# A change to a kernel

A Trainium2 kernel in Tile. Each change is traced through the code before it is run; then its result is given, and at the end why.

## The inputs

From the reference program:

~~~python
kernel_name = 'mk_decoder_postln_d1_seqx_r4_9b2fac'
~~~

The reference program's inputs, by name, type and shape:

~~~text
x: float32 [4, 512, 512]
ctx_1024: float32 [4, 512, 256]
L0_attn_Wc: float32 [512, 256]
L0_attn_bc: float32 [256]
L0_attn_Wq: float32 [256, 256]
L0_attn_bq: float32 [256]
L0_attn_Wk: float32 [256, 256]
L0_attn_bk: float32 [256]
L0_attn_Wv: float32 [256, 256]
L0_attn_bv: float32 [256]
L0_attn_rel_bias: float32 [257]
L0_attn_Wd: float32 [256, 512]
L0_attn_bd: float32 [512]
L0_xattn_in_proj_w: float32 [512, 256]
L0_xattn_conv_w: float32 [512, 4]
L0_xattn_conv_b: float32 [512]
L0_xattn_x_proj_w: float32 [48, 512]
L0_xattn_dt_proj_w: float32 [512, 16]
L0_xattn_dt_proj_b: float32 [512]
L0_xattn_A_log: float32 [512, 16]
L0_xattn_D: float32 [512]
L0_ffn_W_g: float32 [2048, 512]
L0_ffn_W_u: float32 [2048, 512]
L0_ffn_W_d: float32 [512, 2048]
~~~

## The kernel

This version passes the check below. Lines that stand in the diff are not repeated here, as marked.

~~~python
from contextlib import ExitStack
import concourse.bass as bass
import concourse.tile as tile
from concourse import mybir
from concourse.bass import ts
# ... lines 6 to 12 stand in the diff
P = 128
B = 4
# ... lines 15 to 21 stand in the diff
DM = 256
DI = 512
NE = DI // P
# ... lines 25 to 33 stand in the diff
@with_exitstack
def decoder_layer_kernel(
# ... lines 36 to 41 stand in the diff
    relb: bass.AP,
    wc: bass.AP,
    wq: bass.AP,
    wk: bass.AP,
    wv: bass.AP,
    wd: bass.AP,
    inT: bass.AP,
    xpT: bass.AP,
    dtT: bass.AP,
    wgT: bass.AP,
    wuT: bass.AP,
    wdT: bass.AP,
    out: bass.AP,
# ... lines 55 to 70 stand in the diff
    make_identity(nc, ident)
    identb = keep.tile([P, P], BF16, tag="identb", name="identb")
    nc.vector.tensor_copy(identb, ident)
    ones = keep.tile([P, P], F32, tag="ones", name="ones")
    nc.gpsimd.memset(ones, 1.0)
# ... lines 76 to 87 stand in the diff
        nc.scalar.activation(rs, rs, AF.Sqrt)
        nc.vector.reciprocal(rs, rs)
# ... lines 90 to 162 stand in the diff
                row[:, :HC].rearrange("p (h d) -> p h d", d=DH),
# ... lines 164 to 187 stand in the diff
            nc.vector.tensor_reduce(top, sc, AX.X, ALU.max)
            nc.gpsimd.tensor_tensor(sc, sc, top.unsqueeze(2).to_broadcast([P, HEADS, P]), ALU.subtract)
# ... lines 190 to 201 stand in the diff
            den = small.tile([P, HEADS, 1], F32, tag="den", name=f"den_{n}")
# ... lines 203 to 420 stand in the diff
    from concourse.bass_utils import run_bass_kernel_spmd
    a = {k: np.asarray(v) for k, v in inputs.items()}
    def at(name):
        return a["L0_attn_" + name]
    def xa(name):
        return a["L0_xattn_" + name]
    def columns(v, n):
        return v.reshape(-1, P, n).transpose(1, 0, 2).reshape(P, -1)
    vectors = [
        (at("bc"), 1),
        (at("bq"), 1),
        (at("bk"), 1),
        (xa("conv_w"), DC),
        (xa("conv_b"), 1),
        (xa("dt_proj_b"), 1),
        (xa("D"), 1),
        (xa("A_log"), DS),
    ]
# ... lines 439 to 444 stand in the diff
        "relb": at("rel_bias")[pos[None, :] - pos[:, None] + P],
        "wc": at("Wc"),
        "wq": at("Wq"),
        "wk": at("Wk"),
        "wv": at("Wv"),
        "wd": at("Wd"),
        "inT": xa("in_proj_w").T,
        "xpT": xa("x_proj_w").T,
        "dtT": xa("dt_proj_w").T,
        "wgT": a["L0_ffn_W_g"].T,
        "wuT": a["L0_ffn_W_u"].T,
        "wdT": a["L0_ffn_W_d"].T,
    }
    arrays = {f"in_{k}_dram": np.ascontiguousarray(v) for k, v in arrays.items()}
    nc = bacc.Bacc("TRN2", target_bir_lowering=False, num_devices=1)
    args = [
        nc.dram_tensor(k, v.shape, mybir.dt.from_np(v.dtype), kind="ExternalInput").ap() for k, v in arrays.items()
    ]
    args.append(nc.dram_tensor("out_0_dram", (B * S, H), F32, kind="ExternalOutput").ap())
    with tile.TileContext(nc) as tc:
        decoder_layer_kernel(tc, *args)
    r = run_bass_kernel_spmd(nc, [arrays], core_ids=[0])
    return r.results[0]["out_0_dram"].reshape(B, S, H)
~~~

## The check

Each version is built for the chip and then run in the instruction-level simulator with its race detector on. The run must end, and the outputs must be finite and agree with the reference within bounds. A version can fail by a data race, a semaphore race, a deadlock, NaN or inf, wrong values, a read of memory that it has not written, or a refusal by the build. The simulator fills memory that was never written with NaN and refuses most reads of bytes that still belong to an earlier tile. Tile gives a tile its slot at its first write; tiles of one tag take their slots in the order in which the code first writes them, while other ready work may be reordered; a deadlock over slots is found when the kernel is built.

## Change 1, to the kernel above

~~~diff
--- before.py
+++ after.py
@@ -6,7 +6,9 @@
 from concourse.masks import make_identity
 from concourse._compat import with_exitstack
 F32 = mybir.dt.float32
+F32R = mybir.dt.float32r
 BF16 = mybir.dt.bfloat16
+F8 = mybir.dt.float8e4
 AF = mybir.ActivationFunctionType
 ALU = mybir.AluOpType
 AX = mybir.AxisListType
@@ -15,7 +17,9 @@
 S = 512
 H = 512
 NT = S // P
+NC = H // P
 HC = 256
+NM = HC // P
 HEADS = 16
 DH = 16
 HPC = P // DH
@@ -25,9 +29,10 @@
 DS = 16
 DC = 4
 DR = 16
-NG = 2
+XD = DR + 2 * DS
 FF = 2048
 NF = FF // P
+HS = S // 2
 ROUND = 1.5 * 2.0**23
 C_BC, C_BQ, C_BK, C_CW, C_CB, C_DTB, C_D, C_AL = 0, 2, 4, 6, 22, 26, 30, 34
 N_COLS = 98
@@ -36,6 +41,7 @@
     ctx: ExitStack,
     tc: tile.TileContext,
     x: bass.AP,
+    xT: bass.AP,
     hidT: bass.AP,
     cols: bass.AP,
     rows: bass.AP,
@@ -55,16 +61,11 @@
 ):
     nc = tc.nc
     keep = ctx.enter_context(tc.tile_pool(name="keep", bufs=1, side="left"))
-    small = ctx.enter_context(tc.tile_pool(name="small", bufs=3, side="left"))
+    small = ctx.enter_context(tc.tile_pool(name="small", bufs=4, side="left"))
     psum = ctx.enter_context(tc.tile_pool(name="psum", bufs=4, space=bass.MemoryType.PSUM))
     dram = ctx.enter_context(tc.tile_pool(name="dram", bufs=2, space=bass.MemoryType.DRAM))
-    def bank(tag, name, dtype=F32):
-        return psum.tile([P, 512], dtype, tag=tag, name=name)
-    xs = [[keep.tile([P, H], F32, tag=f"x{b}_{t}", name=f"x{b}_{t}") for t in range(NT)] for b in range(B)]
-    def load_x(b):
-        for t in range(NT):
-            nc.sync.dma_start(out=xs[b][t], in_=x[ts(b * NT + t, P), :])
-    load_x(0)
+    def bank(name, dtype=F32):
+        return psum.tile([P, 512], dtype, tag="mm", name=name)
     col = keep.tile([P, N_COLS], F32, tag="col", name="col")
     nc.scalar.dma_start(out=col, in_=cols)
     ident = keep.tile([P, P], F32, tag="ident", name="ident")
@@ -76,12 +77,16 @@
     a_neg = keep.tile([P, NE * DS], F32, tag="a_neg", name="a_neg")
     nc.scalar.activation(a_neg, col[:, C_AL : C_AL + NE * DS], AF.Exp)
     nc.vector.tensor_scalar_mul(a_neg, a_neg, -1.0)
-    def moments(tiles, eps, what):
-        n = len(tiles)
+    bq_s = keep.tile([P, NM], F32, tag="bq_s", name="bq_s")
+    nc.vector.tensor_scalar_mul(bq_s, col[:, C_BQ : C_BQ + NM], DH**-0.5)
+    def col_at(c0, e):
+        return col[:, c0 + e : c0 + e + 1]
+    def moments(v, eps, what):
+        n = v.shape[1]
         mv = small.tile([P, n, 2], F32, tag="mv", name=f"mv_{what}")
-        for i, v in enumerate(tiles):
+        for i in range(n):
             st = small.tile([P, 6], F32, tag="st", name=f"st_{what}_{i}")
-            nc.vector.bn_stats(st, v)
+            nc.vector.bn_stats(st, v[:, i, :])
             nc.vector.bn_aggr(mv[:, i, :], st)
         rs = small.tile([P, n], F32, tag="rs", name=f"rs_{what}")
         nc.vector.tensor_scalar_add(rs, mv[:, :, 1], eps)
@@ -90,73 +95,186 @@
         return mv, rs
     def normalize(dst, src, mv, rs, i):
         nc.vector.tensor_scalar(dst, src, mv[:, i, 0:1], rs[:, i : i + 1], ALU.subtract, ALU.mult)
-    ssm_stack = ExitStack()
-    mw = ssm_stack.enter_context(tc.tile_pool(name="mw", bufs=1, side="right"))
-    mp = ssm_stack.enter_context(tc.tile_pool(name="mp", bufs=2, side="right"))
+    mw = ctx.enter_context(tc.tile_pool(name="mw", bufs=1, side="right"))
+    mp = ctx.enter_context(tc.tile_pool(name="mp", bufs=2, side="right"))
+    in_s = mw.tile([P, DM // P, DI], F32, tag="in_s", name="in_s")
+    nc.sync.dma_start(out=in_s, in_=inT.rearrange("(c p) n -> p c n", p=P))
+    xp_s = mw.tile([P, NE, XD], F32, tag="xp_s", name="xp_s")
+    nc.sync.dma_start(out=xp_s, in_=xpT.rearrange("(c p) n -> p c n", p=P))
+    dt_s = mw.tile([DR, DI], F32, tag="dt_s", name="dt_s")
+    nc.sync.dma_start(out=dt_s, in_=dtT)
+    x1d = [dram.tile([P, NT, H], F32, tag=f"x1d{b}", name=f"x1d{b}", bufs=1) for b in range(B)]
+    ssm_state = {}
+    def ssm_inputs(b):
+        hT = mp.tile([P, DM // P, S], F32, tag="ex", name=f"hT{b}", bufs=1)
+        nc.sync.dma_start(out=hT, in_=hidT[b].rearrange("(c p) n -> p c n", p=P))
+        u = mp.tile([P, NE, S], F32, tag="u", name=f"u{b}", bufs=1)
+        xz = mp.tile([P, NE, DC - 1 + S], F32, tag="ln", name=f"xz{b}", bufs=1)
+        nc.gpsimd.memset(xz[:, :, : DC - 1], 0.0)
+        for e in range(NE):
+            pi = bank(f"in_ps{b}_{e}")
+            for c in range(DM // P):
+                nc.tensor.matmul(
+                    pi, lhsT=in_s[:, c, ts(e, P)], rhs=hT[:, c, :], start=(c == 0), stop=(c == DM // P - 1)
+                )
+            nc.scalar.copy(xz[:, e, DC - 1 :], pi)
+            w0 = C_CW + e * DC
+            nc.scalar.activation(
+                u[:, e, :], pi, AF.Identity, scale=col[:, w0 + DC - 1 : w0 + DC], bias=col_at(C_CB, e)
+            )
+            for k in range(DC - 1):
+                nc.vector.scalar_tensor_tensor(
+                    u[:, e, :], xz[:, e, k : k + S], col[:, w0 + k : w0 + k + 1], u[:, e, :], ALU.mult, ALU.add
+                )
+            yield
+        nc.scalar.activation(u, u, AF.Silu)
+        px = bank(f"xd_ps{b}")
+        for e in range(NE):
+            nc.tensor.matmul(px[:XD, :], lhsT=xp_s[:, e, :], rhs=u[:, e, :], start=(e == 0), stop=(e == NE - 1))
+        xd = mp.tile([XD, S], F32, tag="xd", name=f"xd{b}", bufs=1)
+        nc.scalar.copy(xd, px[:XD, :])
+        bd_ = dram.tile([DS, S], F32, tag="bcd", name=f"bcd{b}")
+        nc.sync.dma_start(out=bd_, in_=xd[DR : DR + DS, :])
+        pt = bank(f"xdT_ps{b}")
+        for t in range(NT):
+            nc.tensor.transpose(pt[:, t * XD : (t + 1) * XD], xd[:, ts(t, P)], ident[:XD, :XD])
+        xdT = mp.tile([P, NT, XD], F32, tag="xdT", name=f"xdT{b}")
+        nc.scalar.copy(xdT.rearrange("p t k -> p (t k)"), pt[:, : NT * XD])
+        yield
+        ex = mp.tile([P, NE, S], F32, tag="ex", name=f"ex{b}", bufs=1)
+        ln = mp.tile([P, NE, S], F32, tag="ln", name=f"ln{b}", bufs=1)
+        delta = mp.tile([P, NE, S], F32, tag="delta", name=f"delta{b}")
+        for e in range(NE):
+            pd = bank(f"dt_ps{b}_{e}")
+            nc.tensor.matmul(pd, lhsT=dt_s[:, ts(e, P)], rhs=xd[:DR, :], start=True, stop=True)
+            nc.scalar.activation(ex[:, e, :], pd, AF.Abs, bias=col_at(C_DTB, e))
+            nc.vector.tensor_scalar(delta[:, e, :], pd, col_at(C_DTB, e), 0.0, ALU.add, ALU.max)
+        nc.scalar.activation(ex, ex, AF.Exp, scale=-1.0)
+        nc.scalar.activation(ln, ex, AF.Ln, bias=1.0)
+        yield
+        du = mp.tile([P, NE, S], F32, tag="du", name=f"du{b}")
+        for e in range(NE):
+            nc.gpsimd.tensor_tensor(delta[:, e, :], delta[:, e, :], ln[:, e, :], ALU.add)
+            nc.gpsimd.tensor_scalar(ln[:, e, :], ex[:, e, :], 1.0, -1.0, ALU.add, ALU.add)
+            nc.gpsimd.tensor_tensor(ln[:, e, :], ex[:, e, :], ln[:, e, :], ALU.subtract)
+            nc.gpsimd.tensor_tensor(delta[:, e, :], delta[:, e, :], ln[:, e, :], ALU.add)
+            nc.gpsimd.tensor_tensor(du[:, e, :], delta[:, e, :], u[:, e, :], ALU.mult)
+            nc.scalar.activation(u[:, e, :], u[:, e, :], AF.Copy, scale=col_at(C_D, e))
+            yield
+        acc = mp.tile([P, NT, DI], F32, tag="acc", name=f"acc{b}")
+        for t in range(NT):
+            pt = bank(f"DuT_ps{b}_{t}")
+            for e in range(NE):
+                nc.tensor.transpose(pt[:, ts(e, P)], u[:, e, ts(t, P)], ident)
+            nc.scalar.copy(acc[:, t, :], pt)
+        ssm_state[b] = (delta, du, acc, xdT, bd_)
+        yield
+    def ssm_steps(b):
+        delta, du, acc, xdT, bd_ = ssm_state[b]
+        for n in range(DS):
+            bb = mp.tile([P, S], F32, tag="bb", name=f"bb{b}_{n}", bufs=3)
+            nc.sync.dma_start(out=bb, in_=bd_[n : n + 1, :].to_broadcast([P, S]))
+            sts = []
+            for g in range(NE // 2):
+                st = mp.tile([P, 2, S], F32, tag="state", name=f"state{b}_{n}_{g}", bufs=5)
+                nc.gpsimd.tensor_tensor(
+                    st, du[:, 2 * g : 2 * g + 2, :], bb.unsqueeze(1).to_broadcast([P, 2, S]), ALU.mult
+                )
+                for j in range(2):
+                    e = 2 * g + j
+                    da = psum.tile([P, S], F32, tag="da", name=f"da{b}_{n}_{e}", bufs=2)
+                    a = e * DS + n
+                    nc.scalar.activation(da, delta[:, e, :], AF.Exp, scale=a_neg[:, a : a + 1])
+                    nc.vector.tensor_tensor_scan(st[:, j, :], da, st[:, j, :], 0.0, ALU.mult, ALU.add)
+                    sts.append(st[:, j, :])
+            for t in range(NT):
+                pt = psum.tile([P, DI], F32, tag="sT", name=f"sT{b}_{n}_{t}", bufs=2)
+                for e in range(NE):
+                    nc.tensor.transpose(pt[:, ts(e, P)], sts[e][:, ts(t, P)], ident)
+                nc.vector.scalar_tensor_tensor(
+                    acc[:, t, :],
+                    pt,
+                    xdT[:, t, DR + DS + n : DR + DS + n + 1],
+                    acc[:, t, :],
+                    ALU.mult,
+                    ALU.add,
+                )
+            yield
+    def ssm_gate(b, xs):
+        acc = ssm_state[b][2]
+        nc.sync.dma_start(out=xs, in_=x1d[b])
+        z = mp.tile([P, NE, S], F32, tag="ln", name=f"z{b}", bufs=1)
+        nc.scalar.activation(z, xs, AF.Silu)
+        for t in range(NT):
+            pt = bank(f"zT_ps{b}_{t}")
+            for e in range(NE):
+                nc.tensor.transpose(pt[:, ts(e, P)], z[:, e, ts(t, P)], ident)
+            nc.vector.tensor_tensor(acc[:, t, :], acc[:, t, :], pt, ALU.mult)
+            nc.gpsimd.tensor_tensor(xs[:, t, :], xs[:, t, :], acc[:, t, :], ALU.add)
+        mv, rs2 = moments(xs, 1e-5, f"m{b}")
+        for t in range(NT):
+            normalize(xs[:, t, :], xs[:, t, :], mv, rs2, t)
     attn_stack = ExitStack()
-    aw = attn_stack.enter_context(tc.tile_pool(name="aw", bufs=1, side="left"))
-    ap = attn_stack.enter_context(tc.tile_pool(name="ap", bufs=2, side="left"))
-    wc_s = aw.tile([P, H // P, HC], F32, tag="wc", name="wc_s")
-    nc.scalar.dma_start(out=wc_s, in_=wc.rearrange("(c p) n -> p c n", p=P))
-    wqkv = []
-    for name, w in (("q", wq), ("k", wk), ("v", wv)):
-        w_s = aw.tile([P, HC // P, HC], F32, tag=f"w{name}", name=f"w{name}_s")
-        nc.scalar.dma_start(out=w_s, in_=w.rearrange("(c p) n -> p c n", p=P))
-        wqkv.append(w_s)
-    wq_s, wk_s, wv_s = wqkv
-    wd_s = aw.tile([P, HC // P, H], F32, tag="wd", name="wd_s")
-    nc.scalar.dma_start(out=wd_s, in_=wd.rearrange("(c p) n -> p c n", p=P))
-    row = aw.tile([P, HC + H], F32, tag="row", name="row")
-    nc.scalar.dma_start(out=row, in_=rows.to_broadcast([P, HC + H]))
-    bias = aw.tile([P, P], F32, tag="bias", name="bias")
-    nc.scalar.dma_start(out=bias, in_=relb)
-    own = aw.tile([P, HPC], F32, tag="own", name="own")
-    nc.gpsimd.memset(own, 1.0)
-    nc.gpsimd.affine_select(
-        out=own, in_=own, pattern=[[-DH, HPC]], compare_op=ALU.is_ge, fill=0.0, base=0, channel_multiplier=1
-    )
-    nc.gpsimd.affine_select(
-        out=own, in_=own, pattern=[[DH, HPC]], compare_op=ALU.is_ge, fill=0.0, base=DH - 1, channel_multiplier=-1
-    )
-    def attention(b):
-        xT = aw.tile([P, H // P, S], F32, tag="xT", name=f"xT{b}")
-        for c in range(H // P):
-            pt = bank("mm", f"xT_ps{b}_{c}")
-            for t in range(NT):
-                nc.tensor.transpose(pt[:, ts(t, P)], xs[b][t][:, ts(c, P)], ident)
-            nc.scalar.copy(xT[:, c, :], pt)
-        for t in range(NT):
-            nc.gpsimd.tensor_tensor(xs[b][t], xs[b][t], row[:, HC:], ALU.add)
-        cT = aw.tile([P, HC // P, S], F32, tag="cT", name=f"cT{b}")
-        for m in range(HC // P):
-            pc = bank("mm", f"c_ps{b}_{m}")
-            for c in range(H // P):
-                nc.tensor.matmul(
-                    pc, lhsT=wc_s[:, c, ts(m, P)], rhs=xT[:, c, :], start=(c == 0), stop=(c == H // P - 1)
-                )
-            nc.vector.tensor_scalar_add(cT[:, m, :], pc, col[:, C_BC + m : C_BC + m + 1])
-        qT = aw.tile([P, HC // P, S], F32, tag="qT", name=f"qT{b}")
-        kT = aw.tile([P, HC // P, S], F32, tag="kT", name=f"kT{b}")
-        for dst, w_s, c0, scale in ((qT, wq_s, C_BQ, DH**-0.5), (kT, wk_s, C_BK, 1.0)):
-            for m in range(HC // P):
-                pq = bank("mm", f"qk_ps{b}_{c0}_{m}")
-                for c in range(HC // P):
+    def attn_setup():
+        aw = attn_stack.enter_context(tc.tile_pool(name="aw", bufs=1, side="left"))
+        ap = attn_stack.enter_context(tc.tile_pool(name="ap", bufs=2, side="left"))
+        ws = {}
+        ws["c"] = aw.tile([P, NC, HC], F32, tag="wc", name="wc_s")
+        nc.scalar.dma_start(out=ws["c"], in_=wc.rearrange("(c p) n -> p c n", p=P))
+        for name, w in (("q", wq), ("k", wk), ("v", wv)):
+            ws[name] = aw.tile([P, NM, HC], F32, tag=f"w{name}", name=f"w{name}_s")
+            nc.scalar.dma_start(out=ws[name], in_=w.rearrange("(c p) n -> p c n", p=P))
+        ws["d"] = aw.tile([P, NM, H], F32, tag="wd", name="wd_s")
+        nc.scalar.dma_start(out=ws["d"], in_=wd.rearrange("(c p) n -> p c n", p=P))
+        ws["row"] = aw.tile([P, HC + H], F32, tag="row", name="row")
+        nc.scalar.dma_start(out=ws["row"], in_=rows.to_broadcast([P, HC + H]))
+        ws["bias"] = aw.tile([P, P], F32, tag="bias", name="bias")
+        nc.scalar.dma_start(out=ws["bias"], in_=relb)
+        own = aw.tile([P, HPC], F32, tag="own", name="own")
+        nc.gpsimd.memset(own, 1.0)
+        nc.gpsimd.affine_select(
+            out=own, in_=own, pattern=[[-DH, HPC]], compare_op=ALU.is_ge, fill=0.0, base=0, channel_multiplier=1
+        )
+        nc.gpsimd.affine_select(
+            out=own, in_=own, pattern=[[DH, HPC]], compare_op=ALU.is_ge, fill=0.0, base=DH - 1, channel_multiplier=-1
+        )
+        ws["own"] = own
+        return aw, ap, ws
+    def attention(b, aw, ap, ws):
+        xt = aw.tile([P, NC, S], F32, tag="xT", name=f"xT{b}")
+        nc.sync.dma_start(out=xt, in_=xT[b].rearrange("(c p) n -> p c n", p=P))
+        xs = aw.tile([P, NT, H], F32, tag="xa", name=f"xa{b}")
+        nc.sync.dma_start(out=xs, in_=x[b * S : (b + 1) * S, :].rearrange("(t p) n -> p t n", p=P))
+        row = ws["row"]
+        cT = aw.tile([P, NM, S], F32, tag="cT", name=f"cT{b}")
+        for m in range(NM):
+            pc = bank(f"c_ps{b}_{m}")
+            for c in range(NC):
+                nc.tensor.matmul(pc, lhsT=ws["c"][:, c, ts(m, P)], rhs=xt[:, c, :], start=(c == 0), stop=(c == NC - 1))
+            nc.scalar.activation(cT[:, m, :], pc, AF.Identity, bias=col_at(C_BC, m))
+        yield
+        qT = aw.tile([P, NM, S], F32, tag="qT", name=f"qT{b}")
+        kT = aw.tile([P, NM, S], F32, tag="kT", name=f"kT{b}")
+        for dst, w_s, bcol, scale in (
+            (qT, ws["q"], bq_s, DH**-0.5),
+            (kT, ws["k"], col[:, C_BK : C_BK + NM], 1.0),
+        ):
+            for m in range(NM):
+                pq = bank(f"{dst.name}_ps_{m}")
+                for c in range(NM):
                     nc.tensor.matmul(
-                        pq, lhsT=w_s[:, c, ts(m, P)], rhs=cT[:, c, :], start=(c == 0), stop=(c == HC // P - 1)
+                        pq, lhsT=w_s[:, c, ts(m, P)], rhs=cT[:, c, :], start=(c == 0), stop=(c == NM - 1)
                     )
-                nc.vector.tensor_scalar(
-                    dst[:, m, :], pq, col[:, c0 + m : c0 + m + 1], scale, ALU.add, ALU.mult
-                )
+                nc.scalar.activation(dst[:, m, :], pq, AF.Identity, bias=bcol[:, m : m + 1], scale=scale)
+        yield
         for w in range(NT):
             n = f"{b}_{w}"
             tok = ts(w, P)
             v1 = ap.tile([P, HEADS, DH + 1], F32, tag="v1", name=f"v1_{n}")
             nc.gpsimd.memset(v1[:, :, DH : DH + 1], 1.0)
-            pv = bank("mm", f"v_ps{n}")
-            for c in range(HC // P):
-                nc.tensor.matmul(
-                    pv[:, :HC], lhsT=cT[:, c, tok], rhs=wv_s[:, c, :], start=(c == 0), stop=(c == HC // P - 1)
-                )
+            pv = bank(f"v_ps{n}")
+            for c in range(NM):
+                nc.tensor.matmul(pv[:, :HC], lhsT=cT[:, c, tok], rhs=ws["v"][:, c, :], start=(c == 0), stop=(c == NM - 1))
             nc.vector.tensor_tensor(
                 v1[:, :, :DH],
                 pv[:, :HC].rearrange("p (h d) -> p h d", d=DH),
@@ -164,24 +282,22 @@
                 ALU.add,
             )
             sc = ap.tile([P, HEADS, P], F32, tag="sc", name=f"sc_{n}", bufs=1)
-            for c in range(HC // P):
+            for c in range(NM):
                 kh = ap.tile([P, HPC, P], F32, tag="kh", name=f"kh_{n}_{c}")
                 nc.gpsimd.tensor_tensor(
                     kh,
                     kT[:, c : c + 1, tok].to_broadcast([P, HPC, P]),
-                    own.unsqueeze(2).to_broadcast([P, HPC, P]),
+                    ws["own"].unsqueeze(2).to_broadcast([P, HPC, P]),
                     ALU.mult,
                 )
                 for g in range(2):
-                    psc = bank("mm", f"sc_ps{n}_{c}_{g}")
-                    nc.tensor.matmul(
-                        psc, lhsT=qT[:, c, tok], rhs=kh[:, 4 * g : 4 * g + 4, :], start=True, stop=True
-                    )
+                    psc = bank(f"sc_ps{n}_{c}_{g}")
+                    nc.tensor.matmul(psc, lhsT=qT[:, c, tok], rhs=kh[:, 4 * g : 4 * g + 4, :], start=True, stop=True)
                     h0 = c * HPC + 4 * g
                     nc.vector.tensor_tensor(
                         sc[:, h0 : h0 + 4, :],
                         psc.rearrange("p (h k) -> p h k", k=P),
-                        bias.unsqueeze(1).to_broadcast([P, 4, P]),
+                        ws["bias"].unsqueeze(1).to_broadcast([P, 4, P]),
                         ALU.add,
                     )
             top = small.tile([P, HEADS], F32, tag="top", name=f"top_{n}")
@@ -190,12 +306,12 @@
             nc.scalar.activation(sc, sc, AF.Exp)
             scT = ap.tile([P, HEADS, P], F32, tag="scT", name=f"scT_{n}", bufs=1)
             for g in range(HEADS // 4):
-                pt = bank("mm", f"scT_ps{n}_{g}")
+                pt = bank(f"scT_ps{n}_{g}")
                 for j in range(4):
                     nc.tensor.transpose(pt[:, ts(j, P)], sc[:, 4 * g + j, :], ident)
                 dst = scT[:, 4 * g : 4 * g + 4, :].rearrange("p h k -> p (h k)")
                 nc.scalar.copy(dst, pt)
-            pa = bank("mm", f"a_ps{n}")
+            pa = bank(f"a_ps{n}")
             pa3 = pa[:, : HEADS * (DH + 1)].rearrange("p (h d) -> p h d", d=DH + 1)
             for h in range(HEADS):
                 nc.tensor.matmul(pa3[:, h, :], lhsT=scT[:, h, :], rhs=v1[:, h, :], start=True, stop=True)
@@ -203,218 +319,173 @@
             nc.vector.reciprocal(den, pa3[:, :, DH : DH + 1])
             at = ap.tile([P, HC], F32, tag="at", name=f"at_{n}")
             nc.vector.tensor_tensor(
-                at.rearrange("p (h d) -> p h d", d=DH),
-                pa3[:, :, :DH],
-                den.to_broadcast([P, HEADS, DH]),
-                ALU.mult,
+                at.rearrange("p (h d) -> p h d", d=DH), pa3[:, :, :DH], den.to_broadcast([P, HEADS, DH]), ALU.mult
             )
-            pt = bank("mm", f"aT_ps{n}")
-            for c in range(HC // P):
+            pt = bank(f"aT_ps{n}")
+            for c in range(NM):
                 nc.tensor.transpose(pt[:, ts(c, P)], at[:, ts(c, P)], ident)
             aT = ap.tile([P, HC], F32, tag="aT", name=f"aT_{n}")
             nc.scalar.copy(aT, pt[:, :HC])
-            po = bank("mm", f"o_ps{n}")
-            for c in range(HC // P):
-                nc.tensor.matmul(
-                    po, lhsT=aT[:, ts(c, P)], rhs=wd_s[:, c, :], start=(c == 0), stop=(c == HC // P - 1)
-                )
-            nc.vector.tensor_tensor(xs[b][w], xs[b][w], po, ALU.add)
-        mv, rs = moments(xs[b], 1e-5, f"a{b}")
+            po = bank(f"o_ps{n}")
+            for c in range(NM):
+                nc.tensor.matmul(po, lhsT=aT[:, ts(c, P)], rhs=ws["d"][:, c, :], start=(c == 0), stop=(c == NM - 1))
+            nc.gpsimd.tensor_tensor(xs[:, w, :], xs[:, w, :], row[:, HC:], ALU.add)
+            nc.vector.tensor_tensor(xs[:, w, :], xs[:, w, :], po, ALU.add)
+            yield
+        mv, rs = moments(xs, 1e-5, f"a{b}")
         for t in range(NT):
-            normalize(xs[b][t], xs[b][t], mv, rs, t)
-    def ssm_weights():
-        in_s = mw.tile([P, DM // P, DI], F32, tag="in_s", name="in_s")
-        nc.sync.dma_start(out=in_s, in_=inT.rearrange("(c p) n -> p c n", p=P))
-        xp_s = mw.tile([P, NE, DR + 2 * DS], F32, tag="xp_s", name="xp_s")
-        nc.sync.dma_start(out=xp_s, in_=xpT.rearrange("(c p) n -> p c n", p=P))
-        dt_s = mw.tile([DR, DI], F32, tag="dt_s", name="dt_s")
-        nc.sync.dma_start(out=dt_s, in_=dtT)
-        return in_s, xp_s, dt_s
-    def col_at(c0, e):
-        return col[:, c0 + e : c0 + e + 1]
-    def temp(name):
-        return mp.tile([P, S], F32, tag="temp", name=name, bufs=5)
-    def ssm_inputs(b, in_s, xp_s, dt_s):
-        hT = mw.tile([P, DM // P, S], F32, tag="hT", name=f"hT{b}")
-        nc.sync.dma_start(out=hT, in_=hidT[b].rearrange("(c p) n -> p c n", p=P))
-        us, deltas, dus = [], [], []
-        for e in range(NE):
-            pi = bank("mm", f"in_ps{b}_{e}")
-            for c in range(DM // P):
-                nc.tensor.matmul(
-                    pi, lhsT=in_s[:, c, ts(e, P)], rhs=hT[:, c, :], start=(c == 0), stop=(c == DM // P - 1)
-                )
-            xz = mp.tile([P, DC - 1 + S], F32, tag="xz", name=f"xz{b}_{e}")
-            nc.gpsimd.memset(xz[:, : DC - 1], 0.0)
-            nc.scalar.copy(xz[:, DC - 1 :], pi)
-            u = mp.tile([P, S], F32, tag="u", name=f"u{b}_{e}", bufs=6)
-            w0 = C_CW + e * DC
-            nc.scalar.activation(u, pi, AF.Identity, scale=col[:, w0 + DC - 1 : w0 + DC])
-            for k in range(DC - 1):
-                nc.vector.scalar_tensor_tensor(
-                    u, xz[:, k : k + S], col[:, w0 + k : w0 + k + 1], u, ALU.mult, ALU.add
-                )
-            us.append(u)
-        for e in range(NE):
-            nc.scalar.activation(us[e], us[e], AF.Silu, bias=col_at(C_CB, e))
-        px = bank("mm", f"xd_ps{b}")
-        for e in range(NE):
-            nc.tensor.matmul(px[: DR + 2 * DS, :], lhsT=xp_s[:, e, :], rhs=us[e], start=(e == 0), stop=(e == NE - 1))
-        xd = mp.tile([DR + 2 * DS, S], F32, tag="xd", name=f"xd{b}")
-        nc.vector.tensor_copy(xd, px[: DR + 2 * DS, :])
-        bcd = dram.tile([2 * DS, S], F32, tag="bcd", name=f"bcd{b}")
-        nc.sync.dma_start(out=bcd, in_=xd[DR:, :])
-        es, rs = [], []
-        for e in range(NE):
-            pd = bank("mm", f"dt_ps{b}_{e}")
-            nc.tensor.matmul(pd, lhsT=dt_s[:, ts(e, P)], rhs=xd[:DR, :], start=True, stop=True)
-            t = temp(f"t{b}_{e}")
-            nc.scalar.activation(t, pd, AF.Abs, bias=col_at(C_DTB, e))
-            r = mp.tile([P, S], F32, tag="delta", name=f"delta{b}_{e}", bufs=6)
-            nc.vector.tensor_scalar(r, pd, col_at(C_DTB, e), 0.0, ALU.add, ALU.max)
-            es.append(t)
-            rs.append(r)
-        for e in range(NE):
-            nc.scalar.activation(es[e], es[e], AF.Exp, scale=-1.0)
-        for e in range(NE):
-            ln = temp(f"ln{b}_{e}")
-            nc.scalar.activation(ln, es[e], AF.Ln, bias=1.0)
-            nc.gpsimd.tensor_tensor(rs[e], rs[e], ln, ALU.add)
-            nc.gpsimd.tensor_scalar(ln, es[e], 1.0, -1.0, ALU.add, ALU.add)
-            nc.gpsimd.tensor_tensor(ln, es[e], ln, ALU.subtract)
-            nc.gpsimd.tensor_tensor(rs[e], rs[e], ln, ALU.add)
-            du = mp.tile([P, S], F32, tag="du", name=f"du{b}_{e}", bufs=6)
-            nc.gpsimd.tensor_tensor(du, rs[e], us[e], ALU.mult)
-            deltas.append(rs[e])
-            dus.append(du)
-        return us, deltas, dus, bcd
-    def ssm(b, us, deltas, dus, bcd):
-        ys = [bank("y", f"y_ps{b}_{e}") for e in range(NE)]
-        for g in range(DS // NG):
-            bb = mp.tile([P, NG, S], F32, tag="bb", name=f"bb{b}_{g}")
-            cc = mp.tile([P, NG, S], F32, tag="cc", name=f"cc{b}_{g}")
-            for dst, r0 in ((bb, g * NG), (cc, DS + g * NG)):
-                src = bcd[r0 : r0 + NG, :].rearrange("(o n) l -> o (n l)", o=1)
-                nc.sync.dma_start(
-                    out=dst.rearrange("p n l -> p (n l)"), in_=src.to_broadcast([P, NG * S])
-                )
-            for e in range(NE):
-                n = f"{b}_{g}_{e}"
-                da = mp.tile([P, NG, S], F32, tag="da", name=f"da{n}", bufs=3)
-                for j in range(NG):
-                    a = e * DS + g * NG + j
-                    nc.scalar.activation(da[:, j, :], deltas[e], AF.Exp, scale=a_neg[:, a : a + 1])
-                st = mp.tile([P, NG, S], F32, tag="state", name=f"state{n}", bufs=3)
-                nc.vector.tensor_tensor(st, dus[e].unsqueeze(1).to_broadcast([P, NG, S]), bb, ALU.mult)
-                for j in range(NG):
-                    nc.vector.tensor_tensor_scan(st[:, j, :], da[:, j, :], st[:, j, :], 0.0, ALU.mult, ALU.add)
-                nc.vector.tensor_tensor(st, st, cc, ALU.mult)
-                for j in range(NG):
-                    nc.tensor.matmul(
-                        ys[e],
-                        lhsT=ident,
-                        rhs=st[:, j, :],
-                        start=(g == 0 and j == 0),
-                        stop=(g == DS // NG - 1 and j == NG - 1),
-                    )
-        for e in range(NE):
-            z = temp(f"z{b}_{e}")
-            nc.scalar.activation(z, xs[b][e], AF.Silu)
-            nc.vector.scalar_tensor_tensor(us[e], us[e], col_at(C_D, e), ys[e], ALU.mult, ALU.add)
-            nc.gpsimd.tensor_tensor(us[e], us[e], z, ALU.mult)
-        for t in range(NT):
-            pt = bank("y", f"yT_ps{b}_{t}")
-            for e in range(NE):
-                nc.tensor.transpose(pt[:, ts(e, P)], us[e][:, ts(t, P)], ident)
-            nc.vector.tensor_tensor(xs[b][t], xs[b][t], pt, ALU.add)
-        mv, rs2 = moments(xs[b], 1e-5, f"m{b}")
-        for t in range(NT):
-            normalize(xs[b][t], xs[b][t], mv, rs2, t)
-    def ffn(b, fp, sg, su, sd):
-        qT = fp.tile([P, H // P, S], BF16, tag="qT", name=f"fqT{b}")
-        mv, rs = moments(xs[b], 1e-8, f"f{b}")
-        amax = small.tile([P, NT], F32, tag="amax", name=f"amax{b}")
+            normalize(xs[:, t, :], xs[:, t, :], mv, rs, t)
+        nc.sync.dma_start(out=x1d[b], in_=xs)
+        yield
+    def ffn_setup():
+        fw = ctx.enter_context(tc.tile_pool(name="fw", bufs=1, side="left"))
+        fp = ctx.enter_context(tc.tile_pool(name="fp", bufs=2, side="left"))
+        sg = fw.tile([P, NC, FF], F8, tag="sg", name="sg")
+        su = fw.tile([P, NC, FF], F8, tag="su", name="su")
+        for dst, w in ((sg, wgT), (su, wuT)):
+            for c in range(NC):
+                for k in range(0, FF, 512):
+                    raw = fp.tile([P, 512], F32, tag="xn", name=f"raw_{dst.name}_{c}_{k}")
+                    nc.sync.dma_start(out=raw, in_=w[ts(c, P), k : k + 512])
+                    nc.scalar.activation(dst[:, c, k : k + 512], raw, AF.Sign, saturate=False)
+            yield None
+        sd = fw.tile([P, NF, H], F32R, tag="sd", name="sd")
+        for f in range(NF):
+            raw = fp.tile([P, H], F32, tag="xn", name=f"raw_d_{f}")
+            nc.sync.dma_start(out=raw, in_=wdT[ts(f, P), :])
+            nc.scalar.activation(sd[:, f, :], raw, AF.Sign)
+            if f % 4 == 3:
+                yield None
+        yield fw, fp, sg, su, sd
+    def ffn(b, hf, xs, fw, fp, sg, su, sd):
+        nt = HS // P
+        x2 = xs[:, hf * nt : (hf + 1) * nt, :]
+        n = f"{b}_{hf}"
+        qT = fp.tile([P, NC, HS], BF16, tag="fqT", name=f"fqT{n}")
+        mv, rs = moments(x2, 1e-8, f"f{n}")
+        amax = small.tile([P, nt], F32, tag="amax", name=f"amax{n}")
         qs = []
-        for t in range(NT):
-            v = fp.tile([P, H], F32, tag="xn", name=f"xn{b}_{t}")
-            normalize(v, xs[b][t], mv, rs, t)
+        for t in range(nt):
+            v = fp.tile([P, H], F32, tag="xn", name=f"xn{n}_{t}")
+            normalize(v, x2[:, t, :], mv, rs, t)
             nc.vector.tensor_reduce(amax[:, t : t + 1], v, AX.X, ALU.max, apply_absolute_value=True)
-            s = small.tile([P, 1], F32, tag="s", name=f"s{b}_{t}")
+            s = small.tile([P, 1], F32, tag="s", name=f"s{n}_{t}")
             nc.vector.reciprocal(s, amax[:, t : t + 1])
             nc.vector.tensor_scalar_mul(s, s, 127.0)
             nc.vector.tensor_scalar(v, v, s, ROUND, ALU.mult, ALU.add)
-            q = fp.tile([P, H], BF16, tag="q", name=f"q{b}_{t}", bufs=6)
+            q = fp.tile([P, H], BF16, tag="q", name=f"q{n}_{t}")
             nc.vector.tensor_scalar(q, v, -ROUND, -128.0, ALU.add, ALU.max)
             nc.vector.reciprocal(amax[:, t : t + 1], s)
             qs.append(q)
         inv_s = amax
-        for c in range(H // P):
-            pt = bank("y", f"fqT_ps{b}_{c}", BF16)
-            for t in range(NT):
-                nc.tensor.transpose(pt[:, ts(t, P)], qs[t][:, ts(c, P)], identb)
-            nc.vector.tensor_scalar_min(qT[:, c, :], pt, 127.0)
-        pb = bank("y", f"is_ps{b}")
-        for t in range(NT):
-            dg = fp.tile([P, P], F32, tag="dg", name=f"dg{b}_{t}")
+        for c2 in range(NC // 2):
+            pt = bank(f"fqT_ps{n}_{c2}", BF16)
+            for j in range(2):
+                for t in range(nt):
+                    nc.tensor.transpose(pt[:, j * HS + t * P : j * HS + (t + 1) * P], qs[t][:, ts(2 * c2 + j, P)], identb)
+            nc.vector.tensor_scalar_min(qT[:, 2 * c2 : 2 * c2 + 2, :].rearrange("p c t -> p (c t)"), pt, 127.0)
+        pb = bank(f"is_ps{n}")
+        for t in range(nt):
+            dg = fp.tile([P, P], F32, tag="dg", name=f"dg{n}_{t}")
             nc.gpsimd.tensor_scalar_mul(dg, ident, inv_s[:, t : t + 1])
             nc.tensor.matmul(pb[:, ts(t, P)], lhsT=ones, rhs=dg, start=True, stop=True)
-        isb = fp.tile([P, S], F32, tag="isb", name=f"isb{b}")
-        nc.scalar.copy(isb, pb)
-        ps = []
-        for f in range(NF):
-            pg = bank("mm", f"g_ps{b}_{f}")
-            for c in range(H // P):
-                nc.tensor.matmul(
-                    pg, lhsT=sg[:, c, ts(f, P)], rhs=qT[:, c, :], start=(c == 0), stop=(c == H // P - 1)
-                )
-            pu = bank("mm", f"u_ps{b}_{f}")
-            for c in range(H // P):
-                nc.tensor.matmul(
-                    pu, lhsT=su[:, c, ts(f, P)], rhs=qT[:, c, :], start=(c == 0), stop=(c == H // P - 1)
-                )
-            g = fp.tile([P, S], F32, tag="g", name=f"g{b}_{f}", bufs=3)
-            nc.vector.tensor_tensor(g, pg, isb, ALU.mult)
-            nc.scalar.activation(g, g, AF.Silu)
-            p = fp.tile([P, S], F32, tag="p", name=f"p{b}_{f}", bufs=24)
-            nc.vector.tensor_tensor(p, g, pu, ALU.mult)
-            ps.append(p)
-        for t in range(NT):
-            po = bank("y", f"d_ps{b}_{t}")
-            for f in range(NF):
-                nc.tensor.matmul(po, lhsT=ps[f][:, ts(t, P)], rhs=sd[:, f, :], start=(f == 0), stop=(f == NF - 1))
-            nc.vector.scalar_tensor_tensor(xs[b][t], po, inv_s[:, t : t + 1], xs[b][t], ALU.mult, ALU.add)
-        mv, rs = moments(xs[b], 1e-5, f"o{b}")
-        for t in range(NT):
-            o = fp.tile([P, H], F32, tag="o", name=f"o{b}_{t}")
-            normalize(o, xs[b][t], mv, rs, t)
-            nc.sync.dma_start(out=out[ts(b * NT + t, P), :], in_=o)
-    mws = ssm_weights()
-    for b in range(1, B):
-        load_x(b)
-    for b in range(B):
-        inputs = ssm_inputs(b, *mws)
-        attention(b)
-        if b == B - 1:
-            attn_stack.close()
-            fw = ctx.enter_context(tc.tile_pool(name="fw", bufs=1, side="left"))
-            sg = fw.tile([P, H // P, FF], BF16, tag="sg", name="sg")
-            su = fw.tile([P, H // P, FF], BF16, tag="su", name="su")
-            for dst, w in ((sg, wgT), (su, wuT)):
-                for c in range(H // P):
-                    raw = fw.tile([P, FF], F32, tag="raw", name=f"raw_{dst.name}_{c}", bufs=2)
-                    nc.sync.dma_start(out=raw, in_=w[ts(c, P), :])
-                    nc.scalar.activation(dst[:, c, :], raw, AF.Sign)
-        ssm(b, *inputs)
-    ssm_stack.close()
-    fp = ctx.enter_context(tc.tile_pool(name="fp", bufs=2, side="right"))
-    sd = fp.tile([P, NF, H], F32, tag="sd", name="sd", bufs=1)
-    for f in range(0, NF, 4):
-        nc.sync.dma_start(
-            out=sd[:, f : f + 4, :], in_=wdT[f * P : (f + 4) * P, :].rearrange("(c p) n -> p c n", p=P)
-        )
-        nc.scalar.activation(sd[:, f : f + 4, :], sd[:, f : f + 4, :], AF.Sign)
-    for b in range(B):
-        ffn(b, fp, sg, su, sd)
+        isb = fp.tile([P, HS], F32, tag="isb", name=f"isb{n}")
+        nc.scalar.copy(isb, pb[:, :HS])
+        yield
+        gs = fw.tile([P, NF, HS], F32, tag="gs", name=f"gs{n}")
+        for f2 in range(NF // 2):
+            pg = bank(f"g_ps{n}_{f2}")
+            for j in range(2):
+                for c in range(NC):
+                    nc.tensor.matmul(
+                        pg[:, ts(j, HS)],
+                        lhsT=sg[:, c, ts(2 * f2 + j, P)],
+                        rhs=qT[:, c, :],
+                        start=(c == 0),
+                        stop=(c == NC - 1),
+                    )
+            nc.vector.tensor_tensor(
+                gs[:, 2 * f2 : 2 * f2 + 2, :],
+                pg.rearrange("p (j t) -> p j t", t=HS),
+                isb.unsqueeze(1).to_broadcast([P, 2, HS]),
+                ALU.mult,
+            )
+            if f2 % 4 == 3:
+                yield
+        nc.scalar.activation(gs, gs, AF.Silu)
+        pos = [bank(f"d_ps{n}_{t}") for t in range(nt)]
+        for f2 in range(NF // 2):
+            pu = bank(f"u_ps{n}_{f2}")
+            for j in range(2):
+                for c in range(NC):
+                    nc.tensor.matmul(
+                        pu[:, ts(j, HS)],
+                        lhsT=su[:, c, ts(2 * f2 + j, P)],
+                        rhs=qT[:, c, :],
+                        start=(c == 0),
+                        stop=(c == NC - 1),
+                    )
+            g2 = gs[:, 2 * f2 : 2 * f2 + 2, :]
+            nc.vector.tensor_tensor(g2, g2, pu.rearrange("p (j t) -> p j t", t=HS), ALU.mult)
+            hi = fp.tile([P, 2, HS], F32R, tag="hi", name=f"hi{n}_{f2}")
+            nc.scalar.copy(hi, g2)
+            lo = fp.tile([P, 2, HS], F32R, tag="lo", name=f"lo{n}_{f2}")
+            nc.gpsimd.tensor_tensor(lo, g2, hi.bitcast(F32), ALU.subtract)
+            for j in range(2):
+                f = 2 * f2 + j
+                for part in (hi, lo):
+                    for t in range(nt):
+                        nc.tensor.matmul(
+                            pos[t],
+                            lhsT=part[:, j, ts(t, P)],
+                            rhs=sd[:, f, :],
+                            start=(f == 0 and part is hi),
+                            stop=(f == NF - 1 and part is lo),
+                        )
+            if f2 % 4 == 3:
+                yield
+        for t in range(nt):
+            nc.vector.scalar_tensor_tensor(
+                x2[:, t, :], pos[t], inv_s[:, t : t + 1], x2[:, t, :], ALU.mult, ALU.add
+            )
+        mv, rs = moments(x2, 1e-5, f"o{n}")
+        for t in range(nt):
+            normalize(x2[:, t, :], x2[:, t, :], mv, rs, t)
+        r0 = b * S + hf * HS
+        nc.sync.dma_start(out=out[r0 : r0 + HS, :].rearrange("(t p) n -> p t n", p=P), in_=x2)
+        yield
+    def run(g):
+        for _ in g:
+            pass
+    def chain(*gs):
+        for g in gs:
+            yield from g
+    def weave(main, side, total):
+        done, i = 0, 0
+        for _ in main:
+            i += 1
+            while done * DS < i * total and next(side, run) is not run:
+                done += 1
+        for _ in side:
+            pass
+    aps = attn_setup()
+    run(ssm_inputs(0))
+    weave(ssm_steps(0), chain(attention(0, *aps), ssm_inputs(1), attention(1, *aps)), 26)
+    weave(ssm_steps(1), chain(attention(2, *aps), ssm_inputs(2), attention(3, *aps)), 26)
+    attn_stack.close()
+    res = None
+    for res in ffn_setup():
+        pass
+    fw, fp = res[:2]
+    def later(b):
+        xs = fw.tile([P, NT, H], F32, tag="xs", name=f"xs{b}")
+        ssm_gate(b, xs)
+        yield
+        for hf in range(2):
+            yield from ffn(b, hf, xs, *res)
+    weave(ssm_steps(2), chain(ssm_inputs(3), later(0)), 24)
+    weave(ssm_steps(3), chain(later(1), later(2)), 30)
+    run(later(3))
 def kernel(**inputs):
     import numpy as np
     import concourse.bacc as bacc
@@ -439,6 +510,7 @@
     pos = np.arange(P)
     arrays = {
         "x": a["x"].reshape(B * S, H),
+        "xT": a["x"].transpose(0, 2, 1),
         "hidT": a["ctx_1024"].transpose(0, 2, 1),
         "cols": np.concatenate([columns(v, n) for v, n in vectors], axis=1),
         "rows": np.concatenate([at("bv"), at("bd")])[None, :],
~~~

### Trace

1. The diff, hunk by hunk.
 - Imports and constants: F32R, F8, NC=4, NM=2, XD=48, HS=256. NG goes.
 - Signature: `xT` is added, fed by `"xT"` in the arrays.
 - Pools: `small` goes to bufs 4. `bank` always uses tag "mm" (4 slots). The per-batch `xs` tiles in `keep` go.
 - Helpers: `bq_s` appears, `col_at` moves up, and `moments` takes a 3-D tile.
 - SSM: `ssm_inputs`, `ssm_steps` and `ssm_gate` replace the old block. Tags are ex, u, ln, xd (1 slot), xdT, delta, du, acc (pool default), bb 3, state 5, and PSUM da 2, sT 2. DRAM tiles are x1d0..3 and bcd.
 - Attention: a generator, reading xT and x by DMA and storing x1d[b].
 - FFN: fp8 signs, F32R down weights, half-sequences.
 - Driver: `weave`, `chain`, `later`.
 - Host: the `xT` array.

2. Argument order. The signature now starts x, xT, hidT, cols, rows, relb. The array dict has x, xT, hidT, cols, rows, then relb. They match. xT[b] is [512, 512] and `"(c p) n -> p c n"` gives [128, 4, 512], the shape of `xt`. Closed.

3. PSUM total. "mm" takes 4, "da" 2 and "sT" 2, which makes 8 banks of 2 KiB. [P, 512] F32 is exactly one bank. That fills PSUM and fits.

4. SBUF, right side in bytes.
 - mw: 4096 + 768 + 2048 = 6912.
 - mp: ex 8192, u 8192, ln 4·515·4 = 8240 (8256 padded), xd 2048, xdT 2·768 = 1536, delta 16384, du 16384, acc 16384, bb 6144, state 20480. The sum is 104000.
 - Right total: 110912.

 Left side.
 - keep is about 1984 and small about 1152.
 - Attention phase: aw 46624 and ap 2176 + 8192 + 8192 + 8192 + 4096 = 30848, so 77472. The total is 191520.
 - FFN phase: fw 8192 + 8192 + 32768 + 16384 + 8192 = 73728. fp 4096 + 4096 + 2048 + 1024 + 2048 + 4096 + 4096 = 21504. The total is 110912 + 3136 + 95232 = 209280.

 The Trainium skill's SBUF page gives 224 − 16 = 208 KiB, which is 212992. About 3.7 KB is left, so space does not refuse it. It also shows that no further 8 KiB tile would fit in the FFN phase.

5. Operands.
 - `da` is a PSUM F32 tile written by ScalarE and read by VectorE's scan as its only PSUM input. This is legal by the PSUM page.
 - Every gpsimd input is in SBUF, among them du/bb, delta/ln/ex/u, `hi.bitcast(F32)` with `g2`, and xs/acc.
 - The F32R matmul pairs hi/lo with sd, all F32R. The fp8 stationary against a bf16 moving operand holds ±1 and integers up to 128 in size, exact in value. On mixing those two dtypes the Trainium skill does not say.
 - `saturate=False` is a builder argument that the printed lines do not explain.

6. Accumulation groups. In `pg`, j=0 finishes its four c trips before j=1 issues `start`, so the second clear of the bank's bits meets a finished sum. `pos[0]` and `pos[1]` each own a bank across all 8 f2 trips, with start only at f=0 in `hi`. `pu` then cycles through the other two mm slots. No cut sum here.

7. Who holds each two-slot mp tile, and until when?
 - delta{b}, du{b} and xdT{b} are last read in `ssm_steps(b)`.
 - acc{b} is first written in `ssm_inputs(b)` by `nc.scalar.copy(acc[:, t, :], pt)`, updated in `ssm_steps(b)`, and last used in `ssm_gate(b)`: `acc = ssm_state[b][2]`, `nc.vector.tensor_tensor(acc[:, t, :], acc[:, t, :], pt, ALU.mult)`, then the gpsimd add into xs.
 - `acc = mp.tile([P, NT, DI], F32, tag="acc", name=f"acc{b}")` has no bufs argument and mp has bufs=2, so there are two slots.

8. Code order from the driver.
 - `run(ssm_inputs(0))`: acc0 takes slot one.
 - `weave(ssm_steps(0), chain(attention(0), ssm_inputs(1), attention(1)), 26)`: acc1 takes slot two.
 - `weave(ssm_steps(1), chain(attention(2), ssm_inputs(2), attention(3)), 26)`: acc2 needs a slot.
 - `attn_stack.close()`, `ffn_setup()`.
 - `weave(ssm_steps(2), chain(ssm_inputs(3), later(0)), 24)`: only here does `later(0)` run `ssm_gate(0, xs)`.

 At acc2's first write neither acc0 nor acc1 has had its gate. Even acc3 comes before gate 0, since `ssm_inputs(3)` precedes `later(0)` in the chain.

9. Can reordering of ready work bring gate 0 forward and free acc0? Gate 0 needs `pt = bank(f"zT_ps{b}_{t}")`, an mm tile. Tiles of one tag are first written in code order, so zT_ps0_0 comes after DuT_ps2_0..3. The four DuT_ps2 tiles are read only by `nc.scalar.copy(acc[:, t, :], pt)` with acc = acc2. With acc2 unplaced those copies cannot issue, and the four DuT tiles take all four mm slots and keep them. zT_ps0_0 then gets no bank.

 A second edge: gate 0 writes `xs`, from fw. That pool opens on the left after attn_stack closes. In bytes, 191520 + 95232 is far above 212992, so fw and fp reuse the attention region and wait for attention(3). Attention(3) needs c_ps3 from mm, also behind the DuT_ps2 tiles.

10. Could acc0 be released by anything else? Release follows the last accessor, and gate 0's accesses are traced into the same context. `ssm_steps(0)` finishing does not end acc0's life. The cycle is acc2 waits for acc0's release, which waits for gate 0, then for zT_ps0's mm bank, then for the DuT_ps2 copies, then for acc2. It contains no timing.

11. Remaining places.
 - state: two tiles per n against 5 slots, released by the transposes.
 - ex: hT, then ex; hT's last read is the in_proj matmul before ex is written.
 - ln: xz, ln and z follow in order, each read before the next one's first write.
 - bcd: bufs 2, and bcd{b} ends with steps(b).
 - x1d: one tile per batch, written in attention(b) and read in gate(b).
 - xz's first three columns come from the memset before the taps read them.

 None of these blocks.

12. Weighing. The acc cycle holds on every schedule and is met when slots are allocated, at build, before any value exists. Space fits by 3.7 KB. The operand points that stay open are the fp8/bf16 pair and `saturate=False`; an objection to either would be a refusal while tracing, but no line points to one. The forecast is a deadlock over the two "acc" slots.

Verdict before the run: it deadlocks (chance of passing: 4 in 100).

### Result

The version deadlocked.

~~~text
DeadlockException: Deadlock detected!
Tile v1_3_2_3125 (needed by I-3126, InstMemset from kernel.py::274) is waiting for a slot of tag 'v1' of pool 'ap' (bufs=2); all of that tag's slots are held by v1_3_0_2917, v1_3_1_3000.
Tile c_ps3_0_2845 (needed by I-2846, InstMatmult from kernel.py::253) is waiting for a slot of tag 'mm' of pool 'psum' (bufs=4); all of that tag's slots are held by DuT_ps2_0_2774, DuT_ps2_1_2780, DuT_ps2_2_2786, DuT_ps2_3_2792.
Tile acc2_2773 (needed by I-2779, InstTensorCopy from kernel.py::169) is waiting for a slot of tag 'acc' of pool 'mp' (bufs=2); all of that tag's slots are held by acc0_222, acc1_1198.
Tile sT2_0_2_3582 (needed by I-3583, InstMatmult from kernel.py::193) is waiting for a slot of tag 'sT' of pool 'psum' (bufs=2); all of that tag's slots are held by sT2_0_0_3570, sT2_0_1_3576.
Tile state2_2_1_3675 (needed by I-3676, InstTensorTensor from kernel.py::180) is waiting for a slot of tag 'state' of pool 'mp' (bufs=5); all of that tag's slots are held by state2_0_0_3554, state2_0_1_3562, state2_1_0_3617, state2_1_1_3625, state2_2_0_3667.
Tile bb2_5_3850 (needed by I-3851, InstDMACopy from kernel.py::176) is waiting for a slot of tag 'bb' of pool 'mp' (bufs=3); all of that tag's slots are held by bb2_2_3665, bb2_3_3732, bb2_4_3795.
Tile da2_3_0_3736 (needed by I-3737, InstActivation from kernel.py::187) is waiting for a slot of tag 'da' of pool 'psum' (bufs=2); all of that tag's slots are held by da2_2_2_3677, da2_2_3_3680.
If the tiles on a line above must be live at the same time, raise bufs= for their tag or give some of them another tag.
  line 536, in kernel: with tile.TileContext(nc) as tc:
~~~

## Why change 1 failed

Another version passed the same check. Against the failing version (the hunks that bear on the fault; 2 others are left out):

~~~diff
--- before.py
+++ after.py
@@ -104,6 +104,7 @@
     dt_s = mw.tile([DR, DI], F32, tag="dt_s", name="dt_s")
     nc.sync.dma_start(out=dt_s, in_=dtT)
     x1d = [dram.tile([P, NT, H], F32, tag=f"x1d{b}", name=f"x1d{b}", bufs=1) for b in range(B)]
+    x2d = [dram.tile([P, NT, H], F32, tag=f"x2d{b}", name=f"x2d{b}", bufs=1) for b in range(B)]
     ssm_state = {}
     def ssm_inputs(b):
         hT = mp.tile([P, DM // P, S], F32, tag="ex", name=f"hT{b}", bufs=1)
@@ -200,8 +201,9 @@
                     ALU.add,
                 )
             yield
-    def ssm_gate(b, xs):
+    def ssm_gate(b):
         acc = ssm_state[b][2]
+        xs = mp.tile([P, NT, H], F32, tag="xg", name=f"xg{b}", bufs=1)
         nc.sync.dma_start(out=xs, in_=x1d[b])
         z = mp.tile([P, NE, S], F32, tag="ln", name=f"z{b}", bufs=1)
         nc.scalar.activation(z, xs, AF.Silu)
@@ -214,6 +216,8 @@
         mv, rs2 = moments(xs, 1e-5, f"m{b}")
         for t in range(NT):
             normalize(xs[:, t, :], xs[:, t, :], mv, rs2, t)
+        nc.sync.dma_start(out=x2d[b], in_=xs)
+        yield
     attn_stack = ExitStack()
     def attn_setup():
         aw = attn_stack.enter_context(tc.tile_pool(name="aw", bufs=1, side="left"))
@@ -357,10 +361,11 @@
             if f % 4 == 3:
                 yield None
         yield fw, fp, sg, su, sd
-    def ffn(b, hf, xs, fw, fp, sg, su, sd):
+    def ffn(b, hf, fw, fp, sg, su, sd):
         nt = HS // P
-        x2 = xs[:, hf * nt : (hf + 1) * nt, :]
         n = f"{b}_{hf}"
+        x2 = fp.tile([P, nt, H], F32, tag="x2", name=f"x2_{n}")
+        nc.sync.dma_start(out=x2, in_=x2d[b][:, hf * nt : (hf + 1) * nt, :])
         qT = fp.tile([P, NC, HS], BF16, tag="fqT", name=f"fqT{n}")
         mv, rs = moments(x2, 1e-8, f"f{n}")
         amax = small.tile([P, nt], F32, tag="amax", name=f"amax{n}")
@@ -471,21 +476,16 @@
     aps = attn_setup()
     run(ssm_inputs(0))
     weave(ssm_steps(0), chain(attention(0, *aps), ssm_inputs(1), attention(1, *aps)), 26)
-    weave(ssm_steps(1), chain(attention(2, *aps), ssm_inputs(2), attention(3, *aps)), 26)
+    weave(ssm_steps(1), chain(ssm_gate(0), attention(2, *aps), ssm_inputs(2), attention(3, *aps)), 26)
     attn_stack.close()
     res = None
     for res in ffn_setup():
         pass
-    fw, fp = res[:2]
-    def later(b):
-        xs = fw.tile([P, NT, H], F32, tag="xs", name=f"xs{b}")
-        ssm_gate(b, xs)
-        yield
-        for hf in range(2):
-            yield from ffn(b, hf, xs, *res)
-    weave(ssm_steps(2), chain(ssm_inputs(3), later(0)), 24)
-    weave(ssm_steps(3), chain(later(1), later(2)), 30)
-    run(later(3))
+    ffns = lambda *bs: chain(*[ffn(b, hf, *res) for b in bs for hf in range(2)])
+    weave(ssm_steps(2), chain(ssm_gate(1), ssm_inputs(3), ffns(0)), 26)
+    weave(ssm_steps(3), chain(ssm_gate(2), ffns(1, 2)), 26)
+    run(ssm_gate(3))
+    run(ffns(3))
 def kernel(**inputs):
     import numpy as np
     import concourse.bacc as bacc
~~~

The `acc` tag of pool `mp` has two slots: `acc = mp.tile([P, NT, DI], F32, tag="acc", name=f"acc{b}")` has no `bufs` of its own and `mp` has `bufs=2`. The last user of `acc{b}` is `ssm_gate(b, xs)`. The driver writes acc0, acc1, acc2 and acc3 before `later(0)` runs the first gate. The message shows acc2_2773 waiting with both slots held by acc0_222 and acc1_1198.

Gate 0 cannot be pulled forward. It needs `bank(f"zT_ps{b}_{t}")`, later in the order of tag `mm`, whose four slots are held by DuT_ps2_0 to DuT_ps2_3, and these wait for the copy into acc2 (I-2779). It also needs `xs` from `fw`, opened after `attn_stack.close()`, while attention 3 is stuck at c_ps3_0_2845. The lines on v1, sT2, state2, bb2 and da2 are likely consequences of the same stall.

The deciding rule, slots in code order of first writes and held to the last access, comes from the stated check and the message.

The repair cures it: `ssm_gate(0)` runs before `ssm_inputs(2)`, `ssm_gate(1)` before `ssm_inputs(3)`. Taking `xs` from `mp` (tag `xg`) and passing the result through `x2d` to `ffn` frees the gate from the late pool.

On a chip. The build stops while the instructions are being ordered, so no program exists and nothing reaches a chip.

The trace in hindsight. The forecast was right. Step 8 decided it by setting the driver's order against the two `acc` slots of step 7, and step 9 closed the escape by reordering; its four DuT_ps2 tiles and c_ps3 are in the message as named. No step that the forecast rests on is false. The recounted SBUF totals, 191520 and 209280 against 212992, hold. Step 4's remark that no further 8 KiB tile would fit is not confirmed: the printed hunks of the passing version drop `xs` (8192) and add `xg` (8192) and two slots of `x2` (8192), which makes 217472 by the same count. Whether the two hunks left out save space is not shown. The step 5 doubts did not come true: the message shows ordering reached after tracing, so no refusal came while tracing, and no printed hunk of the passing version touches `saturate=False` or the fp8 with bf16 matmul. Whether the failing version's values would agree with the reference was not run.

To carry over. When a change splits a stage from its consumer and interleaves batches, list the driver's calls in order and check that at each tile's first write some slot of its tag is free or can come free by a last use that does not itself wait for that write, including through the PSUM banks and pools that the last use itself needs.
